# A change to a kernel

A Trainium2 kernel in raw Bass. Each change is traced through the code before it is run; then its result is given, and at the end why.

## The inputs

From the reference program:

~~~python
kernel_name = 'mk_flamingo_gated_d1_seqx_r4_4e5f4d'
~~~

The reference program's inputs, by name, type and shape:

~~~text
x: float32 [8, 256, 512]
ctx_2048: float32 [8, 256, 512]
mask_BxS2_bk0: bool [8, 256]
g_xattn: float32 [1]
g_ffn: float32 [1]
L0_ffn_w_router: float32 [8, 512]
L0_ffn_w_gate: float32 [8, 192, 512]
L0_ffn_w_up: float32 [8, 192, 512]
L0_ffn_w_down: float32 [8, 512, 192]
~~~

## The kernel

This version passes the check below. Parts that the changes do not touch are left out, as marked.

~~~python
import concourse.bass as bass
from concourse import mybir
from concourse.alu_op_type import AluOpType as ALU
from contextlib import ExitStack, nullcontext
B, S, D = 8, 256, 512
T = B * S
E, I = 8, 192
NTK = 16
NT = 39
NTP = 40
NF = 2 * T // 128
KC = 4
DW = 520
NB = 5
ROWS = T + 128 * NB
NU = 5 * E
# ... lines 17 to 22 left out
RB = 6
AHEAD = 12
SCALE = float(D) ** -0.5
def flamingo(nc, x, ctxn, ctxt, mask, gates, wr, wgu, wd1, wd2, cst, cstb, out):
# ... lines 27 to 33 left out
    x2s = nc.dram_tensor("x2s", [ROWS, DW], fp32, kind="Internal").ap()
    ctx = ExitStack()
    with ctx:
        def sb(name, shape, dt=fp32, where=None):
            return (where or ctx).enter_context(nc.sbuf_tensor(name, shape, dt))
        def pb(name):
            return ctx.enter_context(nc.psum_tensor(name, [128, 512], fp32))
        def sem(name):
            return ctx.enter_context(nc.semaphore(name))
        WGh = sb("WGh", [128, E, KC, 2 * I], f32r)
        WGl = sb("WGl", [128, E, KC, 2 * I], f32r)
        WD1h = sb("WD1h", [128, E, D], f32r)
        WD1l = sb("WD1l", [128, E, D], f32r)
        WD2 = sb("WD2", [128, E, D], f32r)
        WGhf = WGh[:].rearrange("p e k c -> p (e k c)")
        WGlf = WGl[:].rearrange("p e k c -> p (e k c)")
        CS = sb("CS", [128, 525])
        ident = CS[:, 0:128]
# ... lines 52 to 63 left out
        ones64 = CS[:, 382:446]
        CB = sb("CB", [128, 272], bf16)
        tri = CB[:, 0:128]
        onesb = CB[:, 128:256]
        idb = CB[:, 256:264]
        ebr = CB[:, 264:272]
        WR = sb("WR", [128, KC, E])
        rs1 = sb("rs1", [128, 16])
        rs2 = sb("rs2", [128, 16])
        nb1 = sb("nb1", [128, 16])
        nb2 = sb("nb2", [128, 16])
        mv1 = sb("mv1", [128, 16, 2])
# ... lines 76 to 79 left out
        rinv = sb("rinv", [128, 16])
        GB = sb("GB", [128, 10])
        comb = sb("comb", [128, 16, E])
        Rn = sb("Rn", [128, 9, E], bf16)
        Rt = sb("Rt", [128, E], bf16)
        MS = sb("MS", [128, 8, 2, E], bf16)
        IXI = sb("IXI", [128, NTP], i32)
        ER = sb("ER", [1, NTP], i32)
        TF = sb("TF", [1, 39])
        TW = sb("TW", [1, 39])
        TN = sb("TN", [1, 3], i32)
        LN = sb("LN", [1, 1], i32)
# ... lines 92 to 112 stand in the diff
        gv = sb("gv", [B, 10], where=a)
        mx = sb("mx", [128, 2, 8], where=a)
        ix = sb("ix", [128, 2, 8], u32, where=a)
        dd = sb("dd", [128, 2, 1], where=a)
        e2 = sb("e2", [128, 2, 1], where=a)
        den = sb("den", [128, 2, 1], where=a)
        cc = sb("cc", [128, 2, 2], where=a)
        OH = sb("OH", [128, 2, 2, E], where=a)
        pc = sb("pc", [128, 2, 2, E], where=a)
        pr = sb("pr", [128, 2, 2, E], where=a)
# ... lines 123 to 125 left out
        nti = sb("nti", [128, E], i32, where=a)
        ntf = sb("ntf", [128, E], where=a)
        pn = sb("pn", [128, 2, E], where=a)
# ... lines 129 to 132 left out
        selE = sb("selE", [128, NTP, E], bf16, where=a)
# ... lines 134 to 139 left out
        XG = sb("XG", [128, NX, DW], where=b_)
        XTh = sb("XTh", [128, 2, KC, 128], f32r, where=b_)
        XTl = sb("XTl", [128, 2, KC, 128], f32r, where=b_)
        SG = sb("SG", [128, 2, I], where=b_)
        H = sb("H", [128, 2, 256], where=b_)
        HTh = sb("HTh", [128, 2, 2, 128], f32r, where=b_)
        HTl = sb("HTl", [128, 2, 2, 128], f32r, where=b_)
        EJ = sb("EJ", [128, NTP, E], where=b_)
        cj8 = sb("cj8", [128, 2, E], where=b_)
# ... lines 149 to 158 stand in the diff
        s_x = [sem(f"s_xb{i}") for i in range(NXT)]
        s_ct = [sem(f"s_ct{i}") for i in range(2)]
        s_cx = [sem(f"s_cx{i}") for i in range(2)]
        s_ws = [sem(f"s_ws{i}") for i in range(NST)]
        s_z = sem("s_z")
        s_zd = sem("s_zd")
        s_d = sem("s_d")
        s_gt = sem("s_gt")
        s_gv = sem("s_gv")
        s_gb = sem("s_gb")
        s_gbc = sem("s_gbc")
        s_mb = sem("s_mb")
# ... lines 171 to 176 left out
        s_xt = sem("s_xt")
        s_sc = sem("s_sc")
        s_mx = sem("s_mx")
        s_ex = sem("s_ex")
        s_tp = sem("s_tp")
        s_pt = sem("s_pt")
        s_pv = sem("s_pv")
        s_x2 = sem("s_x2")
# ... lines 185 to 193 stand in the diff
        s_ms = sem("s_ms")
        s_rn = sem("s_rn")
        s_ms0 = sem("s_ms0")
        s_cum = sem("s_cum")
        s_cr = sem("s_cr")
        s_cb = sem("s_cb")
        s_oh = sem("s_oh")
# ... lines 201 to 206 left out
        s_cnt = sem("s_cnt")
# ... lines 208 to 231 left out
        block = ctx.enter_context(nc.Block())
# ... lines 233 to 244 left out
        STEPS = NTK + 9
# ... lines 246 to 250 left out
        @block.sync
        def _(sp):
            def loadx(k):
                if k >= NXT:
                    sp.wait_ge(s_so[(k - NXT) % 4], 16 * ((k - NXT) // 4 + 1))
                    sp.wait_ge(s_y2, k - NXT + 1)
                sp.dma_start(X[:, k % NXT, :], x[k // 2][:, k % 2, :]).then_inc(s_x[k % NXT], 16)
# ... lines 258 to 268 stand in the diff
                if part(u)[1] == 4 and u >= 10:
                    sp.wait_ge(s_wl, 5 * part(u)[0] - 5)
                sp.dma_start(wunit(u)[1], wunit(u)[0]).then_inc(s_ws[u % NST], 16)
            loadx(0)
            sp.dma_start(CS[:, :], cst).then_inc(s_c, 16)
# ... lines 274 to 284 stand in the diff
            for u in units(1):
                loadw(u)
            for k in range(4, NXT):
                loadx(k)
            sp.wait_ge(s_z, 1)
            for i in range(NB):
                r = slice(T + 128 * i, T + 128 * i + 128)
                sp.dma_start(x2s[r, :], Z).then_inc(s_zd, 16)
                sp.dma_start(out[r, :], Z[:, 0:D]).then_inc(s_zd, 16)
            for s in range(STEPS + 2):
# ... lines 295 to 298 left out
                if NXT <= s + 3 < NTK:
# ... lines 300 to 302 left out
                if s == NTK + 3:
                    for u in range(NUA, NU):
                        loadw(u)
                k = s - 4
                if 0 <= k < NTK:
                    sp.wait_ge(s_y2, k + 1)
                    sp.dma_start(rows(x2s, k)[:, 0:D], Y2[:, k % 2, :]).then_inc(s_sy[k % 2], 16)
                k = s - 3
# ... lines 311 to 318 stand in the diff
        @block.gpsimd
        def _(pool):
            pool.memset(Z, 0.0).then_inc(s_z, 1)
            pool.wait_ge(s_c, 16)
            last = [None]
            def settle():
                if last[0]:
                    pool.wait_ge(*last[0])
            def rstd(mv, k, rs, s_in, s_out):
                last[0] = (s_out, k + 1)
                pool.wait_ge(s_in, k + 1)
                pool.tensor_tensor(out=rs[:, k:k + 1], in0=mv[:, k, 1:2], in1=mhalf, op=ALU.pow).then_inc(s_out, 1)
            def lo(u):
# ... lines 332 to 337 left out
                pool.tensor_tensor(out=low, in0=raw[p], in1=hi[p].bitcast(fp32), op=ALU.subtract).then_inc(s_wl, 1)
                last[0] = (s_wl, u + 1)
                if half:
                    settle()
            rstd(mv1, 0, rs1, s_st1, s_rs1)
            rstd(mv1, 1, rs1, s_st1, s_rs1)
            for s in range(STEPS):
                if s != NTK + 2:
                    for u in units(s - 1)[0:1]:
                        lo(u)
                if 0 <= s - 3 < NTK:
                    rstd(mv2, s - 3, rs2, s_st2, s_rs2)
                for u in units(s - 1)[0 if s == NTK + 2 else 1:]:
                    lo(u)
                if s + 2 < NTK:
                    rstd(mv1, s + 2, rs1, s_st1, s_rs1)
# ... lines 354 to 379 left out
            for j in range(NT):
                with lives(pool, live, j):
# ... lines 382 to 384 left out
                    pool.indirect_dma_start(out=out, out_offset=bass.IndirectOffsetOnAxis(ap=IXI[:, j:j + 1], axis=0),
                                            in_=YT[:, j % NB, :], in_offset=None, compute_op=ALU.add)\
# ... lines 387 to 399 left out
        def _(act):
            act.wait_ge(s_m, 32)
            act.activation(gt[:, :], gr[:, :], ACT.Tanh).then_inc(s_gt, 1)
            def ev1(k):
# ... lines 404 to 406 left out
                act.activation(XLT[:, k % 2, :, :], A0[:, :].rearrange("p (k c) -> p k c", k=KC), ACT.Copy)\
                    .then_inc(s_xt, 1)
            def exp(k):
                act.wait_ge(s_mx, k + 1)
                if k >= 2:
                    act.wait_ge(s_tp, k - 1)
                act.activation(P[:, k % 2, :], SC[k % 2][:, 0:S], ACT.Exp, bias=nmx[:, k:k + 1], scale=SCALE,
                               accum_out=rsum[:, k:k + 1]).then_inc(s_ex, 1)
            def evp(k):
# ... lines 416 to 429 stand in the diff
                    act.wait_ge(s_t1, k)
                act.activation(XL[:, :], X[:, k % NXT, :], ACT.Identity, bias=nb1[:, k:k + 1],
                               scale=rs1[:, k:k + 1]).then_inc(s_xl, 1)
            def x2ln(k):
                act.wait_ge(s_nb2, k + 1)
# ... lines 435 to 441 stand in the diff
            def hi(u):
                act.wait_ge(s_ws[u % NST], 16 * (u // NST + 1))
# ... lines 444 to 459 stand in the diff
                    act.activation(e2[:, :, :], dd[:, :, :], ACT.Exp).then_inc(s_e2, 1)
                if 0 <= s - 3 < NTK:
                    x2ln(s - 3)
                if 0 <= s - 1 < NTK:
                    exp(s - 1)
                for u in units(s):
                    hi(u)
            act.activation(rsum[:, 0:1], rinv[:, 0:1], ACT.Silu)
            act.wait_ge(s_ejp, 1)
            act.wait_ge(s_ixi, 1)
            act.activation(EJ[:, :, :], PL[:, 0:NTP * E].rearrange("p (j e) -> p j e", e=E), ACT.Copy,
                           scale=GB[:, 8:9])\
                .then_inc(s_ej, 1)
            def xhi(j):
# ... lines 474 to 476 left out
                act.activation(XTh[:, j % 2, :, :], (A0, A1)[j % 2][:, :].rearrange("p (k c) -> p k c", k=KC),
                               ACT.Copy).then_inc(s_xh, 1)
            def silu(j):
# ... lines 480 to 482 left out
                act.activation(SG[:, j % 2, :], SC[j % 2][:, 0:I], ACT.Silu).then_inc(s_sg, 1)
            def hhi(j):
# ... lines 485 to 487 left out
                act.activation(HTh[:, j % 2, :, :], (PC, PTB)[j % 2][:, 0:256].rearrange("p (k c) -> p k c", k=2),
                               ACT.Copy).then_inc(s_hh, 1)
            def yev(j):
# ... lines 491 to 494 left out
                act.activation(YT[:, j % NB, :], (PO, PL)[j % 2][:, :], ACT.Copy, scale=cj[:, j % 4:j % 4 + 1])\
# ... lines 496 to 514 left out
        def _(dve):
# ... lines 516 to 520 left out
            dve.memset(MS[:, :, :, :], 0.0).then_inc(s_ms0, 1)
            dve.memset(Rn[:, 0, :], 0.0).then_inc(s_rn, 1)
            dve.memset(mb[:, :], 0.0)
            link(dve.memset(gv[:, :], 0.0))
            def mark(ins):
                chain[0] += 1
                ins.then_inc(s_d, 1)
                return chain[0]
            def need(n):
                dve.wait_ge(s_d, n)
            def stats(src, mv, k, s_out):
                n = mark(dve.bn_stats(st[:, k % 2, :], src))
                yield
                need(n)
                n = mark(dve.bn_aggr(mv[:, k, :], st[:, k % 2, :]))
                yield
                need(n)
                dve.tensor_scalar(mv[:, k, 1:2], mv[:, k, 1:2], EPS, None, ALU.add).then_inc(s_out, 1)
                yield
            def st1(k):
                dve.wait_ge(s_x[k % NXT], 16 * (k // NXT + 1))
                yield from stats(X[:, k % NXT, :], mv1, k, s_st1)
            def nbias(mv, rs, nb, k, s_in, s_out):
                dve.wait_ge(s_in, k + 1)
                dve.tensor_scalar(nb[:, k:k + 1], mv[:, k, 0:1], rs[:, k:k + 1], -1.0, ALU.mult, ALU.mult)\
                    .then_inc(s_out, 1)
                yield
            def rowmax(k):
# ... lines 549 to 554 stand in the diff
            done = {}
            def norm(k):
                if k == 0:
                    dve.wait_ge(s_gb, 1)
                    dve.tensor_copy(GB[:, :], PC[:, 0:10]).then_inc(s_gbc, 1)
                    dve.wait_ge(s_gbc, 1)
                dve.wait_ge(s_ex, k + 1)
                n = mark(dve.reciprocal(rinv[:, k:k + 1], rsum[:, k:k + 1]))
                yield
                need(n)
                n = mark(dve.tensor_tensor(rinv[:, k:k + 1], rinv[:, k:k + 1], GB[:, k // 2:k // 2 + 1], ALU.mult))
                done[k] = n
                yield
            def x2(k):
# ... lines 569 to 594 stand in the diff
                n = mark(dve.tensor_tensor(OH[:, :, :, :], io8,
                                           ix[:, :, 0:2].unsqueeze(3).to_broadcast([128, 2, 2, E]), ALU.is_equal))
                yield
                need(n)
                dve.tensor_tensor(MS[:, b, :, :], OH[:, :, 0, :], OH[:, :, 1, :], ALU.add).then_inc(s_ms, 1)
                yield
                if b >= RB:
                    return
                dve.wait_ge(s_ms, b + 1)
                dve.wait_ge(s_rn, b + 1)
                n = mark(dve.tensor_tensor(Rt[:, :], Rn[:, b, :], MS[:, b, 0, :], ALU.add))
                yield
                need(n)
                dve.tensor_tensor(Rn[:, b + 1, :], Rt[:, :], MS[:, b, 1, :], ALU.add).then_inc(s_rn, 1)
                yield
            def slots(b):
                dve.wait_ge(s_cum, b + 1)
                dve.tensor_tensor(pr[:, :, :, :], OH[:, :, :, :],
                                  PC[:, 0:16].rearrange("p (i e) -> p i e", i=2).unsqueeze(2)
                                  .to_broadcast([128, 2, 2, E]), ALU.mult).then_inc(s_cr, 1)
                yield
                dve.wait_ge(s_cr, b + 1)
                n = mark(dve.reduce_sum(sl[:, :, :], pr[:, :, :, :], AX.X))
                yield
                need(n)
                n = mark(dve.tensor_scalar(Qi[:, :, :], sl[:, :, :], 1.0 / 128, -0.49609375, ALU.mult, ALU.add))
                yield
                need(n)
                n = mark(dve.scalar_tensor_tensor(out=rr[:, :, :], in0=Qi[:, :, :], scalar=-128.0, in1=sl[:, :, :],
                                                  op0=ALU.mult, op1=ALU.add))
                yield
                if b:
                    dve.wait_ge(s_tab, b)
                dve.tensor_tensor(TA[:, :, :], io128.unsqueeze(1).to_broadcast([128, 4, 128]),
                                  Qi[:, :, :].rearrange("p i k -> p (i k)").unsqueeze(2).to_broadcast([128, 4, 128]),
                                  ALU.is_equal)
                yield
                need(n)
                for i in range(2):
                    for k in range(2):
                        dve.tensor_scalar(TB[:, 2 * i + k, :], io128, rr[:, i, k:k + 1],
                                          tv[:, 2 * b + i:2 * b + i + 1], ALU.is_equal, ALU.mult).then_inc(s_oh, 1)
                        yield
            def coefs(b):
                dve.wait_ge(s_e2, b + 1)
                n = mark(dve.tensor_scalar(den[:, :, :], e2[:, :, :], 1.0, None, ALU.add))
                yield
                need(n)
                n = mark(dve.reciprocal(cc[:, :, 0:1], den[:, :, :]))
                yield
                need(n)
                n = mark(dve.tensor_tensor(cc[:, :, 1:2], cc[:, :, 0:1], e2[:, :, :], ALU.mult))
                yield
                need(n)
                n = mark(dve.tensor_tensor(pc[:, :, :, :], OH[:, :, :, :],
                                           cc[:, :, :].unsqueeze(3).to_broadcast([128, 2, 2, E]), ALU.mult))
                yield
                need(n)
                dve.tensor_tensor(comb[:, 2 * b:2 * b + 2, :], pc[:, :, 0, :], pc[:, :, 1, :], ALU.add)\
                    .then_inc(s_cb, 1)
# ... lines 655 to 661 stand in the diff
                yield
                need(n)
                n = mark(dve.tensor_tensor(pn[:, :, :], lte, ntf[:, :].unsqueeze(1).to_broadcast([128, 2, E]),
                                           ALU.mult))
                yield
                need(n)
                n = mark(dve.reduce_sum(sv[:, :], pn[:, :, :], AX.X))
                yield
                need(n)
                n = mark(dve.tensor_scalar(bad[:, :], sv[:, 1:2], lq, 1000.0, ALU.is_le, ALU.mult))
                yield
                need(n)
                n = mark(dve.scalar_tensor_tensor(out=jq[:, :], in0=sv[:, 0:1], scalar=lq, in1=bad[:, :],
                                                  op0=ALU.add, op1=ALU.add))
                yield
                need(n)
                dve.tensor_scalar(sel[:, :], io40, jq[:, 0:1], None, ALU.is_equal).then_inc(s_sel, 1)
                yield
            def braid(p, q):
                for _ in p:
                    next(q, None)
                    yield
                yield from q
            def queue(*parts):
                for p in parts:
                    yield from p
            side = []
            def weave(main, every):
                def step():
                    while side:
                        if next(side[0], side) is not side:
                            return
                        side.pop(0)
                wait = 0
                for _ in main:
# ... lines 697 to 699 left out
                while every > 1 and side:
                    step()
            for _ in st1(0):
                pass
            dve.wait_ge(s_c, 16)
            dve.wait_ge(s_m, 32)
            link(dve.tensor_scalar(mbf, mrow[:, :], 1e30, -1e30, ALU.mult, ALU.add))
# ... lines 707 to 720 stand in the diff
                    main.append(st1(s + 2))
                if 0 <= s - 3 < NTK:
                    main.append(nbias(mv2, rs2, nb2, s - 3, s_rs2, s_nb2))
                if 0 <= s - 1 < NTK:
                    main.append(rowmax(s - 1))
                if s + 2 < NTK:
# ... lines 727 to 743 stand in the diff
            dve.tensor_tensor(selE[:, :, :], sel[:, :].unsqueeze(2).to_broadcast([128, NTP, E]),
                              eq8.unsqueeze(1).to_broadcast([128, NTP, E]), ALU.mult).then_inc(s_sel, 1)
            dve.wait_ge(s_tab, B)
            dve.tensor_copy(Tsb[:, :], PTB[:, 0:128]).then_inc(s_sel, 1)
            dve.wait_ge(s_ixp, 1)
            link(dve.scalar_tensor_tensor(out=zz, in0=PC[:, 0:NTP], scalar=0.0, in1=padr, op0=ALU.is_equal,
                                          op1=ALU.mult))
            dve.scalar_tensor_tensor(out=IXI[:, :], in0=PC[:, 0:NTP], scalar=float(T), in1=zz,
                                     op0=ALU.add, op1=ALU.add).then_inc(s_ixi, 1)
            dve.wait_ge(s_erp, 1)
            dve.tensor_copy(ER[:, :], PO[0:1, 0:NTP]).then_inc(s_er, 1)
            dve.wait_ge(s_er, 1)
            link(dve.tensor_tensor(TF[:, :], ER[:, 1:40], ER[:, 0:39], ALU.not_equal))
            link(dve.tensor_tensor(TW[:, :], TF[:, :], bit[0:1, :], ALU.mult))
# ... lines 758 to 762 left out
            def xlo(j):
                dve.wait_ge(s_xh, j + 1)
                dve.tensor_tensor(XTl[:, j % 2, :, :], (A0, A1)[j % 2][:, :].rearrange("p (k c) -> p k c", k=KC),
                                  XTh[:, j % 2, :, :].bitcast(fp32), ALU.subtract).then_inc(s_xlo, 1)
            def mul(j):
# ... lines 768 to 770 left out
                dve.tensor_tensor(H[:, j % 2, 0:I], SG[:, j % 2, :], SC[j % 2][:, I:2 * I], ALU.mult)
                dve.tensor_tensor(H[:, j % 2, I:256], SG[:, j % 2, 128:I], SC[j % 2][:, I + 128:2 * I], ALU.mult)\
                    .then_inc(s_h, 1)
            def hlo(j):
                dve.wait_ge(s_hh, j + 1)
                dve.tensor_tensor(HTl[:, j % 2, :, :],
                                  (PC, PTB)[j % 2][:, 0:256].rearrange("p (k c) -> p k c", k=2),
                                  HTh[:, j % 2, :, :].bitcast(fp32), ALU.subtract).then_inc(s_hl, 1)
            def coef(j):
                if j >= 4:
                    dve.wait_ge(s_y, j - 3)
                link(dve.tensor_tensor(cj8[:, j % 2, :], XG[:, j % NX, D:DW], EJ[:, j, :], ALU.mult))
# ... lines 783 to 796 left out
        def _(pe):
            def warm(n, m=CB[:, 0:128]):
                for _ in range(n):
                    pe.matmul(S0[:, 0:128], m, m, start=True, stop=True)
            def t1(k):
                pe.wait_ge(s_xl, k + 1)
                if k:
                    pe.wait_ge(s_xt, k)
                for c in range(KC):
                    m = pe.transpose(A0[:, 128 * c:128 * c + 128], XL[:, 128 * c:128 * c + 128], ident)
# ... lines 807 to 814 stand in the diff
                b = k // 2
# ... lines 816 to 825 stand in the diff
                b = k // 2
                pe.wait_ge(s_pt, k + 1)
# ... lines 828 to 853 stand in the diff
                    pe.wait_ge(s_cr, b)
                else:
                    pe.wait_ge(s_gbc, 1)
                pe.wait_ge(s_rn, min(b, RB) + 1)
                for i in range(2):
                    o = PC[:, 8 * i:8 * i + 8]
                    pe.matmul(o, tri, MS[:, b, i, :], start=True, stop=False)
                    pe.matmul(o, onesb, ebr, start=False, stop=False)
                    for t in range(2 * RB, 2 * b) if b > RB else ():
                        pe.matmul(o, onesb, MS[:, t // 2, t % 2, :], start=False, stop=False)
                    if i:
                        pe.matmul(o, onesb, MS[:, b, 0, :], start=False, stop=False)
                    m = pe.matmul(o, onesb, Rn[:, min(b, RB), :], start=False, stop=True)
                m.then_inc(s_cum, 1)
            def tab(b):
                for n in range(4):
                    pe.wait_ge(s_oh, 4 * b + n + 1)
                    m = pe.matmul(PTB[:, 0:128], TA[:, n, :], TB[:, n, :], start=(b == 0 and n == 0),
                                  stop=(b == B - 1 and n == 3))
                m.then_inc(s_tab, 1)
            zeros = MS[:, :, :, :].rearrange("p b i e -> p (b i e)")
            pe.wait_ge(s_ms0, 1)
            pe.wait_ge(s_c, 16)
            for s in range(STEPS):
# ... lines 878 to 889 stand in the diff
                    pe.wait_ge(s_gv, 1)
# ... lines 891 to 924 stand in the diff
                .then_inc(s_ejp, 1)
            warm(32)
            pe.wait_ge(s_er, 1)
            pe.wait_ge(s_wl, NUA)
            pe.wait_ge(s_ixi, 1)
            def expert(j):
                return pe.value_load(ER[0:1, j:j + 1], min_val=0, max_val=E - 1)
            def tx(j):
# ... lines 933 to 935 left out
                for c in range(KC):
                    m = pe.transpose((A0, A1)[j % 2][:, 128 * c:128 * c + 128],
                                     XG[:, j % NX, 128 * c:128 * c + 128], ident)
                m.then_inc(s_tx, 1)
            def gu(j, e):
                if j >= 2:
                    pe.wait_ge(s_h, j - 1)
                o = SC[j % 2][:, 0:2 * I]
                pe.wait_ge(s_xh, j + 1)
                for c in range(KC):
# ... lines 946 to 948 left out
                for c in range(KC):
                    m = pe.matmul(o, XTl[:, j % 2, c, :], WGh[:, bass.ds(e, 1), c, :], start=False, stop=(c == KC - 1))
                m.then_inc(s_gu, 1)
            def th(j):
# ... lines 953 to 955 left out
                o = (PC, PTB)[j % 2]
                for c in range(2):
                    m = pe.transpose(o[:, 128 * c:128 * c + 128], H[:, j % 2, 128 * c:128 * c + 128], ident)
                m.then_inc(s_th, 1)
            def down(j, e):
                o = (PO, PL)[j % 2][:, :]
                if j >= 2:
                    pe.wait_ge(s_y, j - 1)
                elif j == 1:
# ... lines 965 to 975 left out
            for j in range(NT):
                with lives(pe, live, j):
                    if j == NTK:
# ... lines 979 to 1014 left out
def kernel(**inputs):
# ... lines 1016 to 1019 left out
    x = np.ascontiguousarray(g["x"].reshape(B, 128, 2, D))
    ctx = g["ctx_2048"].reshape(B, 128, 2, D)
    ctxn = np.ascontiguousarray(ctx)
    ctxt = np.ascontiguousarray(ctx.reshape(B, 128, 2, KC, 128).transpose(0, 4, 3, 2, 1).reshape(B, 128, KC, S))
# ... lines 1024 to 1026 left out
    wr = np.ascontiguousarray(g["L0_ffn_w_router"].reshape(E, KC, 128).transpose(2, 1, 0))
    wgu = np.concatenate([g["L0_ffn_w_gate"], g["L0_ffn_w_up"]], axis=1)
    wgu = wgu.reshape(E, 2 * I, KC, 128).transpose(3, 0, 2, 1).reshape(128, 24, 512)
# ... lines 1030 to 1039 left out
    arrays = {
        "x": x, "ctxn": ctxn, "ctxt": ctxt, "mask": mask.reshape(B, S), "gates": gates, "wr": wr,
# ... lines 1042 to 1045 left out
    for name, v in arrays.items():
        feed[f"in_{name}"] = v
        args.append(nc.dram_tensor(f"in_{name}", v.shape, mybir.dt.from_np(v.dtype), kind="ExternalInput").ap())
    args.append(nc.dram_tensor("out_0", (ROWS, D), mybir.dt.float32, kind="ExternalOutput").ap())
    flamingo(nc, *args)
    r = run_bass_kernel_spmd(nc, [feed], core_ids=[0])
    return r.results[0]["out_0"][0:T].reshape(B, S, D)
~~~

## The check

Each version is built for the chip and then run in the instruction-level simulator with its race detector on. The run must end, and the outputs must be finite and agree with the reference within bounds. A version can fail by a data race, a semaphore race, a deadlock, NaN or inf, wrong values, a read of memory that it has not written, or a refusal by the build. The simulator fills memory that was never written with NaN and refuses most reads of bytes that still belong to an earlier tile.

## Change 1, to the kernel above

~~~diff
--- before.py
+++ after.py
@@ -92,21 +92,22 @@
         lnf = sb("lnf", [1, 1])
         a = ExitStack()
         X = sb("X", [128, NXT, D], where=a)
-        CT = sb("CT", [128, 2, KC, S], where=a)
-        CX = sb("CX", [128, 2, 2, D], where=a)
+        CT = sb("CT", [128, 2, KC, S + E], where=a)
+        CX = sb("CX", [128, 2, 2, DW], where=a)
         XL = sb("XL", [128, D], where=a)
         XLT = sb("XLT", [128, 2, KC, 128], where=a)
         P = sb("P", [128, 2, S], where=a)
         PT = sb("PT", [128, 2, 2, 128], where=a)
         Y2 = sb("Y2", [128, 2, D], where=a)
-        Y2T = sb("Y2T", [128, KC, 128], where=a)
+        XW = sb("XW", [128, NTK, E], where=a)
+        LG = sb("LG", [128, NTK, E], where=a)
         WS = sb("WS", [128, 2, 512], where=a)
         TA = sb("TA", [128, 4, 128], f32r, where=a)
         TB = sb("TB", [128, 4, 128], f32r, where=a)
         Z = Y2[:].rearrange("p i d -> p (i d)")[:, 0:DW]
         mrow = sb("mrow", [B, S], mybir.dt.uint8, where=a)
         mbf = P[0:B, 0, :]
-        mb = sb("mb", [128, S], bf16, where=a)
+        mb = sb("mb", [128, S + E], bf16, where=a)
         gr = sb("gr", [B, 2], where=a)
         gt = sb("gt", [B, 2], where=a)
         va = sb("va", [B, 1], where=a)
@@ -149,10 +150,17 @@
         cj = sb("cj", [128, 4], where=b_)
         YT = sb("YT", [128, NB, D], where=b_)
         b_.close()
-        A0, A1, S0, S1, PO, PL, PC, PTB = [pb(n) for n in ("A0", "A1", "S0", "S1", "PO", "PL", "PC", "PTB")]
+        A0, A1, S0, S1 = [pb(n) for n in ("A0", "A1", "S0", "S1")]
+        PV = ctx.enter_context(nc.psum_tensor("PV", [128, 1024], fp32))
+        PO, PL = PV[:, 0:512], PV[:, 512:1024]
+        PC, PTB = pb("PC"), pb("PTB")
         SC = [S0, S1]
-        def LG(b):
-            return PL if b < B - 1 else A0
+        HV = DW // 2
+        V0 = 512 - HV
+        CW = [PC[:, 64 + 16 * i:80 + 16 * i] for i in range(2)]
+        WM = PC[:, 96:104]
+        CN = PC[:, 40:48]
+        TP = [A1[:, 0:256], A1[:, 256:512]]
         s_c = sem("s_c")
         s_m = sem("s_m")
         s_cb2 = sem("s_cb2")
@@ -185,9 +193,12 @@
         s_st2 = sem("s_st2")
         s_rs2 = sem("s_rs2")
         s_y2 = sem("s_y2")
-        s_t2 = sem("s_t2")
-        s_y2t = sem("s_y2t")
-        s_rt = sem("s_rt")
+        s_wm = sem("s_wm")
+        s_xw = sem("s_xw")
+        s_lg = sem("s_lg")
+        s_wrc = sem("s_wrc")
+        s_cwp = sem("s_cwp")
+        s_cw = sem("s_cw")
         s_lc = sem("s_lc")
         s_dd = sem("s_dd")
         s_e2 = sem("s_e2")
@@ -258,11 +269,11 @@
             def loadct(b):
                 if b >= 2:
                     sp.wait_ge(s_sc, 2 * (b - 1))
-                sp.dma_start(CT[:, b % 2, :, :], ctxt[b]).then_inc(s_ct[b % 2], 16)
+                sp.dma_start(CT[:, b % 2, :, 0:S], ctxt[b]).then_inc(s_ct[b % 2], 16)
             def loadcx(b):
                 if b >= 2:
                     sp.wait_ge(s_pv, 2 * (b - 1))
-                sp.dma_start(CX[:, b % 2, :, :], ctxn[b]).then_inc(s_cx[b % 2], 16)
+                sp.dma_start(CX[:, b % 2, :, 0:D], ctxn[b]).then_inc(s_cx[b % 2], 16)
             def rows(to, k):
                 return to[k // 2 * S:(k // 2 + 1) * S, :].rearrange("(p i) d -> p i d", i=2)[:, k % 2, :]
             def loadw(u):
@@ -274,11 +285,11 @@
             sp.dma_start(mrow[:], mask).then_inc(s_m, 16)
             sp.dma_start(gr[:, :], gates).then_inc(s_m, 16)
             sp.dma_start(CB[:, :], cstb).then_inc(s_cb2, 16)
+            sp.dma_start(WR[:, :, :], wr).then_inc(s_cb2, 16)
             loadx(1)
             loadct(0)
             loadcx(0)
             loadx(2)
-            sp.dma_start(WR[:, :, :], wr).then_inc(s_cb2, 16)
             loadx(3)
             loadct(1)
             loadcx(1)
@@ -311,8 +322,8 @@
                 if 0 <= k < NTK:
                     sp.wait_ge(s_x2, k + 1)
                     sp.dma_start(rows(out, k), X[:, k % NXT, :]).then_inc(s_so[k % 4], 16)
-                if s >= 9 and s % 2 == 1 and (s - 9) // 2 < B:
-                    b = (s - 9) // 2
+                if s >= 8 and s % 2 == 0 and (s - 8) // 2 < B:
+                    b = (s - 8) // 2
                     sp.wait_ge(s_cb, b + 1)
                     sp.dma_start(x2s[b * S:(b + 1) * S, D:DW].rearrange("(p i) d -> p i d", i=2),
                                  comb[:, 2 * b:2 * b + 2, :]).then_inc(s_scb, 16)
@@ -416,14 +427,8 @@
                 act.wait_ge(s_tp, k + 1)
                 if k >= 2:
                     act.wait_ge(s_pv, k - 1)
-                act.activation(PT[:, k % 2, :, :], SC[k % 2][:, 256:512].rearrange("p (k c) -> p k c", k=2),
+                act.activation(PT[:, k % 2, :, :], TP[k % 2].rearrange("p (k c) -> p k c", k=2),
                                ACT.Copy).then_inc(s_pt, 1)
-            def ev2(k):
-                act.wait_ge(s_t2, k + 1)
-                if k >= 1:
-                    act.wait_ge(s_rt, k)
-                act.activation(Y2T[:, :, :], A1[:, :].rearrange("p (k c) -> p k c", k=KC), ACT.Copy)\
-                    .then_inc(s_y2t, 1)
             def xln(k):
                 act.wait_ge(s_nb1, k + 1)
                 if k:
@@ -435,7 +440,6 @@
                 if k == 0:
                     act.wait_ge(s_zd, 32 * NB)
                 if k >= 2:
-                    act.wait_ge(s_t2, k - 1)
                     act.wait_ge(s_sy[k % 2], 16 * (k // 2))
                 act.activation(Y2[:, k % 2, :], X[:, k % NXT, :], ACT.Identity, bias=nb2[:, k:k + 1],
                                scale=rs2[:, k:k + 1]).then_inc(s_y2, 1)
@@ -444,16 +448,14 @@
                 act.activation(wunit(u)[2], wunit(u)[1], ACT.Copy).then_inc(s_wh, 1)
             xln(0)
             for s in range(STEPS):
-                if 0 <= s - 4 < NTK:
-                    ev2(s - 4)
                 if s < NTK:
                     ev1(s)
                 if s + 1 < NTK:
                     xln(s + 1)
                 if 0 <= s - 2 < NTK:
                     evp(s - 2)
-                if s >= 7 and s % 2 == 1 and (s - 7) // 2 < B:
-                    b = (s - 7) // 2
+                if s == 2 * B + 3 or s >= 6 and s % 2 == 0 and (s - 6) // 2 < B - 1:
+                    b = (s - 5) // 2
                     act.wait_ge(s_dd, b + 1)
                     if b:
                         act.wait_ge(s_cb, b)
@@ -549,6 +551,9 @@
                 dve.wait_ge(s_sc, k + 1)
                 n = mark(dve.reduce_max(nmx[:, k:k + 1], SC[k % 2][:, 0:S], AX.X))
                 yield
+                dve.tensor_scalar(XW[:, k, :], SC[k % 2][:, S:S + E], mv1[:, k, 1:2], rs1[:, k:k + 1],
+                                  ALU.mult, ALU.mult).then_inc(s_xw, 1)
+                yield
                 need(n)
                 dve.tensor_scalar(nmx[:, k:k + 1], nmx[:, k:k + 1], -SCALE, None, ALU.mult).then_inc(s_mx, 1)
                 yield
@@ -569,26 +574,35 @@
                 need(done[k])
                 dve.wait_ge(s_pv, k + 1)
                 xt = X[:, k % NXT, :]
-                dve.scalar_tensor_tensor(out=xt, in0=PO[:, :], scalar=rinv[:, k:k + 1], in1=xt,
+                dve.wait_ge(s_xw, k + 1)
+                dve.scalar_tensor_tensor(out=LG[:, k, :], in0=PV[:, V0 + D:V0 + DW], scalar=rinv[:, k:k + 1],
+                                         in1=XW[:, k, :], op0=ALU.mult, op1=ALU.add).then_inc(s_lg, 1)
+                dve.scalar_tensor_tensor(out=xt, in0=PV[:, V0:V0 + D], scalar=rinv[:, k:k + 1], in1=xt,
                                          op0=ALU.mult, op1=ALU.add).then_inc(s_x2, 1)
                 yield
                 dve.wait_ge(s_x2, k + 1)
                 yield from stats(xt, mv2, k, s_st2)
             def top2(b):
-                dve.wait_ge(s_rt, 2 * b + 2)
+                dve.wait_ge(s_lg, 2 * b + 2)
                 for i in range(2):
-                    n = mark(dve.max(out=mx[:, i, :], in_=LG(b)[:, 8 * i:8 * i + 8]))
+                    n = mark(dve.max(out=mx[:, i, :], in_=LG[:, 2 * b + i, :]))
                     yield
                 need(n)
                 for i in range(2):
-                    last = dve.max_index(out=ix[:, i, :], in_max=mx[:, i, :], in_values=LG(b)[:, 8 * i:8 * i + 8])
+                    last = dve.max_index(out=ix[:, i, :], in_max=mx[:, i, :], in_values=LG[:, 2 * b + i, :])
                     if i == 0:
                         yield
                 last.then_inc(s_lc, 1)
                 yield
+            def gap(b):
                 if b:
                     dve.wait_ge(s_e2, b)
-                dve.tensor_tensor(dd[:, :, :], mx[:, :, 1:2], mx[:, :, 0:1], ALU.subtract).then_inc(s_dd, 1)
+                n = mark(dve.tensor_tensor(dd[:, :, :], mx[:, :, 1:2], mx[:, :, 0:1], ALU.subtract))
+                yield
+                need(n)
+                dve.wait_ge(s_rs2, 2 * b + 2)
+                dve.tensor_tensor(dd[:, :, :], dd[:, :, :], rs2[:, 2 * b:2 * b + 2].unsqueeze(2), ALU.mult)\
+                    .then_inc(s_dd, 1)
                 yield
             def ranks(b):
                 dve.wait_ge(s_lc, b + 1)
@@ -655,7 +669,7 @@
                 yield
             def tiles():
                 dve.wait_ge(s_cnt, 1)
-                n = mark(dve.tensor_scalar(nti[:, :], PL[:, 0:8], 1.0 / 128, 0.49609375, ALU.mult, ALU.add))
+                n = mark(dve.tensor_scalar(nti[:, :], CN, 1.0 / 128, 0.49609375, ALU.mult, ALU.add))
                 yield
                 need(n)
                 n = mark(dve.tensor_copy(ntf[:, :], nti[:, :]))
@@ -707,14 +721,26 @@
             for _ in nbias(mv1, rs1, nb1, 0, s_rs1, s_nb1):
                 pass
             link(dve.tensor_reduce(va[:, :], mrow[:, :], AX.X, ALU.max))
-            dve.tensor_scalar(mb[0:B, :], mbf, va[:, 0:1], None, ALU.mult).then_inc(s_mb, 1)
+            dve.tensor_scalar(mb[0:B, 0:S], mbf, va[:, 0:1], None, ALU.mult).then_inc(s_mb, 1)
             dve.wait_ge(s_gt, 1)
             link(dve.tensor_scalar(gv[:, 0:8], ident[0:B, 0:B], va[:, 0:1], gt[:, 0:1], ALU.mult, ALU.mult))
             dve.tensor_scalar(gv[:, 8:9], ident[0:B, 0:1], gt[:, 1:2], None, ALU.mult).then_inc(s_gv, 1)
+            dve.wait_ge(s_wm, 1)
+            for i in range(2):
+                dve.scalar_tensor_tensor(out=CT[:, i, :, S:S + E], in0=WM.unsqueeze(1).to_broadcast([128, KC, E]),
+                                         scalar=-1.0 / D, in1=WR[:, :, :], op0=ALU.mult, op1=ALU.add)\
+                    .then_inc(s_wrc, 1)
             for _ in queue(st1(1), nbias(mv1, rs1, nb1, 1, s_rs1, s_nb1)):
                 pass
+            def cwcopy(b):
+                dve.wait_ge(s_cwp, b + 1)
+                dve.tensor_copy(CX[:, b % 2, :, D:DW], CW[b % 2].rearrange("p (i e) -> p i e", i=2))\
+                    .then_inc(s_cw, 1)
+                yield
             for s in range(STEPS):
                 main = []
+                if s >= 2 and s % 2 == 0 and (s - 2) // 2 < B:
+                    main.append(cwcopy((s - 2) // 2))
                 if 0 <= s - 3 < NTK:
                     main.append(x2(s - 3))
                 if s + 2 < NTK:
@@ -727,17 +753,17 @@
                     main.append(nbias(mv1, rs1, nb1, s + 2, s_rs1, s_nb1))
                 if 0 <= s - 1 < NTK:
                     main.append(norm(s - 1))
-                if s >= 6 and s % 2 == 0 and (s - 6) // 2 < B - 1:
-                    side.append(top2((s - 6) // 2))
-                if s >= 8 and s % 2 == 0 and (s - 8) // 2 < B and s != 2 * B + 4:
-                    side.append(slots((s - 8) // 2))
-                if s >= 6 and s % 2 == 0 and (s - 6) // 2 < B - 1:
-                    side.append(ranks((s - 6) // 2))
+                if s >= 5 and s % 2 == 1 and (s - 5) // 2 < B:
+                    side.append(top2((s - 5) // 2))
+                    side.append(ranks((s - 5) // 2))
+                    side.append(gap((s - 5) // 2))
+                    if (s - 5) // 2 == B - 1:
+                        side.append(coefs(B - 1))
+                if s >= 6 and s % 2 == 0 and (s - 6) // 2 < B:
+                    side.append(slots((s - 6) // 2))
+                    if (s - 6) // 2 < B - 1:
+                        side.append(coefs((s - 6) // 2))
                 if s == 2 * B + 4:
-                    side.append(braid(slots(B - 2), queue(top2(B - 1), braid(ranks(B - 1), coefs(B - 1)))))
-                if s >= 7 and s % 2 == 1 and (s - 7) // 2 < B - 1:
-                    side.append(coefs((s - 7) // 2))
-                if s == 2 * B + 6:
                     side[:] = [braid(queue(*side), tiles())]
                 weave(queue(*main), (s >= NTK) + (s >= NTK + 3))
             dve.wait_ge(s_sel, 1)
@@ -807,8 +833,10 @@
                 m.then_inc(s_t1, 1)
             def tp(k):
                 pe.wait_ge(s_ex, k + 1)
+                if k >= 2:
+                    pe.wait_ge(s_pt, k - 1)
                 for c in range(2):
-                    m = pe.transpose(SC[k % 2][:, 256 + 128 * c:384 + 128 * c],
+                    m = pe.transpose(TP[k % 2][:, 128 * c:128 * c + 128],
                                      P[:, k % 2, 128 * c:128 * c + 128], ident)
                 m.then_inc(s_tp, 1)
             def score(k):
@@ -816,10 +844,12 @@
                 pe.wait_ge(s_xt, k + 1)
                 pe.wait_ge(s_ct[b % 2], 16 * (b // 2 + 1))
                 if k >= 2:
-                    pe.wait_ge(s_pt, k - 1)
-                pe.matmul(SC[k % 2][:, 0:S], idb[:, b:b + 1].to_broadcast([128, 128]), mb[:, :], start=True, stop=False)
+                    pe.wait_ge(s_ex, k - 1)
+                    pe.wait_ge(s_xw, k - 1)
+                o = SC[k % 2][:, 0:S + E]
+                pe.matmul(o, idb[:, b:b + 1].to_broadcast([128, 128]), mb[:, :], start=True, stop=False)
                 for c in range(KC):
-                    m = pe.matmul(SC[k % 2][:, 0:S], XLT[:, k % 2, c, :], CT[:, b % 2, c, :],
+                    m = pe.matmul(o, XLT[:, k % 2, c, :], CT[:, b % 2, c, :],
                                   start=False, stop=(c == KC - 1))
                 m.then_inc(s_sc, 1)
             def pv(k):
@@ -828,26 +858,20 @@
                 pe.wait_ge(s_cx[b % 2], 16 * (b // 2 + 1))
                 if k:
                     pe.wait_ge(s_x2, k)
-                for c in range(2):
-                    m = pe.matmul(PO[:, :], PT[:, k % 2, c, :], CX[:, b % 2, c, :], start=(c == 0), stop=(c == 1))
+                pe.wait_ge(s_cw, b + 1)
+                for h in range(2):
+                    for c in range(2):
+                        m = pe.matmul(PV[:, V0 + HV * h:V0 + HV * h + HV], PT[:, k % 2, c, :],
+                                      CX[:, b % 2, c, HV * h:HV * h + HV], start=(c == 0), stop=(c == 1))
                 m.then_inc(s_pv, 1)
-            def t2(k):
-                pe.wait_ge(s_y2, k + 1)
-                if k:
-                    pe.wait_ge(s_y2t, k)
-                for c in range(KC):
-                    m = pe.transpose(A1[:, 128 * c:128 * c + 128], Y2[:, k % 2, 128 * c:128 * c + 128], ident)
-                m.then_inc(s_t2, 1)
-            def rt(k):
-                pe.wait_ge(s_y2t, k + 1)
-                b, i = k // 2, k % 2
-                if b == B - 1:
-                    pe.wait_ge(s_xt, NTK)
-                elif i == 0 and b:
-                    pe.wait_ge(s_lc, b)
-                for c in range(KC):
-                    m = pe.matmul(LG(b)[:, 8 * i:8 * i + 8], Y2T[:, c, :], WR[:, c, :], start=(c == 0), stop=(c == KC - 1))
-                m.then_inc(s_rt, 1)
+            def cxw(b):
+                if b >= 2:
+                    pe.wait_ge(s_cw, b - 1)
+                for i in range(2):
+                    for c in range(KC):
+                        m = pe.matmul(CW[b % 2][:, E * i:E * i + E], CT[:, b % 2, c, 128 * i:128 * i + 128],
+                                      CT[:, b % 2, c, S:S + E], start=(c == 0), stop=(c == KC - 1))
+                m.then_inc(s_cwp, 1)
             def cum(b):
                 pe.wait_ge(s_ms, b + 1)
                 if b:
@@ -878,12 +902,17 @@
                 if s < NTK:
                     t1(s)
                 if s == 0:
+                    pe.wait_ge(s_cb2, 32)
+                    for c in range(KC):
+                        m = pe.matmul(WM, ones64[:, 0:1].to_broadcast([128, 128]), WR[:, c, :], start=(c == 0),
+                                      stop=(c == KC - 1))
+                    m.then_inc(s_wm, 1)
                     warm(20, zeros)
                 if 0 <= s - 2 < NTK:
                     tp(s - 2)
                 if s == 1:
-                    pe.wait_ge(s_cb2, 32)
                     pe.wait_ge(s_mb, 1)
+                    pe.wait_ge(s_wrc, 2)
                 if 0 <= s - 1 < NTK:
                     score(s - 1)
                 if s == 1:
@@ -891,34 +920,25 @@
                     for h in range(2):
                         m = pe.matmul(PC[64 * h:64 * h + 64, 0:10], ones64[0:B, :], gv[:, :], start=True, stop=True)
                     m.then_inc(s_gb, 1)
-                late = s >= NTK
-                if late and 0 <= s - 2 < NTK:
+                if s % 2 == 1 and s // 2 < B:
+                    cxw(s // 2)
+                if 0 <= s - 2 < NTK:
                     pv(s - 2)
                 if s == NTK + 2:
                     pe.wait_ge(s_pt, NTK)
                     warm(15)
-                if 0 <= s - 4 < NTK:
-                    rt(s - 4)
-                if s == NTK + 3:
-                    cum((s - 7) // 2)
-                if not late and 0 <= s - 2 < NTK:
-                    pv(s - 2)
-                if 0 <= s - 3 < NTK:
-                    t2(s - 3)
-                if s >= 7 and s % 2 == 1 and (s - 7) // 2 < B and s != NTK + 3:
-                    cum((s - 7) // 2)
-                if s == 2 * B + 5:
-                    pe.wait_ge(s_ms, B)
-                    pe.wait_ge(s_lc, B - 1)
+                if s >= 5 and s % 2 == 1 and (s - 5) // 2 < B:
+                    cum((s - 5) // 2)
+                if s == 2 * B + 3:
                     for t in range(2 * RB, 2 * B):
-                        pe.matmul(PL[:, 0:8], onesb, MS[:, t // 2, t % 2, :], start=(t == 2 * RB), stop=False)
-                    pe.matmul(PL[:, 0:8], onesb, Rn[:, RB, :], start=False, stop=True).then_inc(s_cnt, 1)
-                if s >= 9 and s % 2 == 1 and (s - 9) // 2 < B:
-                    if s == 2 * B + 7:
+                        pe.matmul(CN, onesb, MS[:, t // 2, t % 2, :], start=(t == 2 * RB), stop=False)
+                    pe.matmul(CN, onesb, Rn[:, RB, :], start=False, stop=True).then_inc(s_cnt, 1)
+                if s >= 6 and s % 2 == 0 and (s - 6) // 2 < B:
+                    if s == 2 * B + 4:
                         pe.wait_ge(s_sel, 1)
                         pe.wait_ge(s_x2, NTK)
                         pe.matmul(PO[0:1, 0:NTP], eq, sel[:, :], start=True, stop=True).then_inc(s_erp, 1)
-                    tab((s - 9) // 2)
+                    tab((s - 6) // 2)
             pe.wait_ge(s_sel, 3)
             pe.matmul(PC[:, 0:NTP], Tsb[:, :], sel[:, :], start=True, stop=True).then_inc(s_ixp, 1)
             pe.matmul(PL[:, 0:NTP * E], onesb, selE[:, :, :].rearrange("p j e -> p (j e)"), start=True, stop=True)\
~~~

### Trace

1. The hunks, in order.
- Buffers: CT gets 264 columns, CX gets 520, mb gets 264. Y2T goes; XW and LG (SBUF, [128,16,8]) come.
- PSUM: PV spans two banks. PO and PL become its halves. V0=252 and HV=260. CW (64:96), WM (96:104) and CN (40:48) lie in PC; TP is the two halves of A1.
- Semaphores: s_t2, s_y2t and s_rt go; s_wm, s_xw, s_lg, s_wrc, s_cwp and s_cw come.
- SP: DMA slices 0:S and 0:D, an earlier WR load, and the comb store at s=8,10,...
- ACT: evp reads TP, ev2 goes, x2ln loses its s_t2 wait, and e2 moves to s=6..18 and 19.
- DVE: XW in rowmax, LG in x2, top2 on LG, a new gap, CN in tiles, centred WR into CT, cwcopy, and new side scheduling.
- PE: WM, tp into A1, score 264 wide, pv in two halves, cxw, no t2 or rt, cum at s=2b+5, CN at s=19, tab at s=2b+6.

2. Space. CT adds 256 B, CX 128, mb 16, XW and LG 1024, and Y2T frees 2048. The total falls. The banks are A0, A1, S0, S1, PV (2), PC, PTB, which is eight.

3. Is the algebra right? WM sums WR over 128 partitions and four chunks, so the scalar -1/D gives the negated mean, provided ones64 holds ones (its fill is left out). SC[:,256:264] is XL@WRc. `mv1[:, k, 1:2]` holds var+eps, and times rs1 that is the standard deviation, so XW = x@WRc. LG adds rinv times P@CX@WRc, hence x2@WRc. Row means vanish and rs2 is positive, so top2 is unchanged; gap multiplies the difference by rs2. ctxt columns are i*128+p, which matches CX[p,i]. The values agree.

4. Are the added columns written? mb is memset in full, then 0:B,0:S is overwritten, and s_mb follows. CT 256:264 is written twice with s_wrc, and PE waits for 2 before score(0). CX 512:520 comes from cwcopy, and pv waits `s_cw, b + 1`. WR is covered by s_cb2 at 32, which needs both DMAs complete. These close.

5. Do operands fit the rules? pv h=0 writes PV 252:512 and h=1 writes 512:772, each inside one bank. LG reads 764:772, X reads 252:764. Each new DVE instruction has one PSUM tensor input; pointer scalars are fp32. The score output is 264 columns in one bank.

6. Can buffers be reloaded too early? loadct(b) waits s_sc 2b-2, which is score(2b-3) at PE step 2b-2. cxw(b-2) is at step 2b-3, earlier, and the Trainium skill's TensorE page says matmuls complete in program order. cwcopy(b) overwrites CX after s_cwp from cxw(b), which follows pv(2b-3) on PE. For b=2, pv(1) is at step 3 and cxw(2) at step 5. Closed.

7. A1: of s_pt, tp(k) waits only for k-1, so could evp(k-1) still be reading the other half of the bank? pv(k-1) sits at PE step k+1, before tp(k) at k+2, and waits s_pt k. At k=2, pv(1) demands s_pt>=2. The bank is quiet.

8. SC: score(k) waits s_ex k-1 and s_xw k-1. The maximum of k-2 precedes its exp, so all readers have ended. PV: pv(k) waits s_x2 k, incremented after the LG read on the in-order DVE.

9. Deadlock. At s=6 ACT waits s_dd 1. gap(0) is queued at DVE step 5 behind about eight side parts, while main has about fourteen yields, and norm(5), which needs exp(5), comes at the end of step 6. In the middle, at s=2b+4, slots and coefs add about fourteen parts, then ten more at 2b+5. This drains before norm(2b+5), if weave takes one per yield (its inner lines are left out). Last: e2(7) at s=19 waits on gap(7), queued at 19. cum(b) at 2b+5 needs ranks(b), queued the same step, and DVE needs score(2b+5) only at 2b+6. No cycle shows.

10. Buffers shared by side parts: OH of b-1 is read by slots and coefs queued before ranks(b). dd waits s_e2 b; e2 waits s_cb b. LG is indexed by k and never reused. Y2 has no PE reader left, so the lost s_t2 wait is covered by s_sy.

11. PC bank. At s=1 PE issues the gate matmul into PC[:,0:10] with s_gb, then `cxw(0)`, whose wait on s_cw applies only from b=2. It writes PC[:,64:80]. DVE in norm(0) waits s_gb 1 and does `tensor_copy(GB[:, :], PC[:, 0:10])`. PE waits s_gbc only in cum(0) at s=5. Does anything put cxw(0) after that copy or before it? The copy waits neither s_cwp nor anything later on PE than score(0) and the gate matmul; s_cwp is waited by cwcopy(0) at DVE step 2. Nothing orders the two. The bytes are disjoint, the bank and quadrants are the same.

12. The same in the middle: at s=7, cxw(3) needs only s_cw 2, then cum(1) follows. DVE cwcopy(3) waits s_cwp 4 and reads PC 96-column territory (CW[1], 80:96) while cum(1) writes PC[:,0:16] as soon as s_ms 2, s_cr 1 and s_rn 2 hold. None of these depends on cwcopy(3). slots(0), reading PC[:,0:16] at DVE step 6, is likewise unordered with cxw(3). Last: at s=19 CN goes into PC 40:48 right after cum(7), whose s_cum lets slots(7) read PC.

13. Correction to step 12: CW[1] is PC 80:96, and WM alone starts at 96. The finding stands. The Trainium skill's PSUM page says a TensorE write and a VectorE access to one bank and quadrant at once raise a collision whatever the columns, and to guard by bank. Before the change every bank had one use at a time: score waited s_pt although the transposed half was other bytes.

14. Forecast. Values, space and waits by bytes hold. The met-first risk is the unguarded sharing of bank PC, from the GB copy beside cxw(0) onwards through each batch. Whether the detector judges by bank or by bytes leaves real doubt; by the bank rule this fails as a conflict.

Verdict before the run: it fails with a data race (chance of passing: 47 in 100).

### Result

The version failed with a data race.

~~~text
PsumBankConflict: PSUM bank conflict (core 0): DVE READ(PC) and the earlier PE WRITE(PC) both use PSUM bank 6, partitions 0-31, and nothing orders them: the earlier instruction is PE instruction #47 and engine DVE is only synchronized with PE instructions through #39.
Prior Instruction I-3728 :  PE Matmult out=[dt.float32@PC_set+72:[[512, 128], [1, 8]]] in=[dt.float32@CT_set+1048:[[2112, 128], [1, 8]], dt.float32@CT_set+920:[[2112, 128], [1, 128]]] start_tensor_calc=False stop_tensor_calc=True tile_size=(128, 128) tile_position=(0, 0)  update:S[s_cwp]++1
Current Instruction I-2286 : DVE TensorCopy wait:S[s_gb]>=1 out=[dt.float32@GB_set:[[10, 128], [1, 10]]] in=[dt.float32@PC_set:[[512, 128], [1, 10]]]  update:S[s_gbc]++1
~~~

## Trying a fix

Step 11 found this: PE #47 is the last `cxw(0)` matmul, at PC+72, and DVE's `tensor_copy` into GB waits only `s_gb`, which reaches PE #39. Step 12 names the later pairs, so `cxw`, `cum` and CN each need the preceding DVE read of their bank finished.

~~~diff
--- before.py
+++ after.py
@@ -160,5 +160,5 @@
         CW = [PC[:, 64 + 16 * i:80 + 16 * i] for i in range(2)]
         WM = PC[:, 96:104]
-        CN = PC[:, 40:48]
+        CN = PL[:, 0:8]
         TP = [A1[:, 0:256], A1[:, 256:512]]
         s_c = sem("s_c")
@@ -866,6 +866,10 @@
                 m.then_inc(s_pv, 1)
             def cxw(b):
-                if b >= 2:
-                    pe.wait_ge(s_cw, b - 1)
+                if b:
+                    pe.wait_ge(s_cw, b)
+                else:
+                    pe.wait_ge(s_gbc, 1)
+                if b >= 3:
+                    pe.wait_ge(s_cr, b - 2)
                 for i in range(2):
                     for c in range(KC):
@@ -874,4 +878,5 @@
                 m.then_inc(s_cwp, 1)
             def cum(b):
+                pe.wait_ge(s_cw, min(b + 3, B))
                 pe.wait_ge(s_ms, b + 1)
                 if b:
@@ -931,4 +936,5 @@
                     cum((s - 5) // 2)
                 if s == 2 * B + 3:
+                    pe.wait_ge(s_x2, NTK)
                     for t in range(2 * RB, 2 * B):
                         pe.matmul(CN, onesb, MS[:, t // 2, t % 2, :], start=(t == 2 * RB), stop=False)
~~~

PE now enters bank PC only after the GB copy, the previous `cwcopy` or the previous `slots` read. CN moves to PL, free after x2(15), so it no longer meets slots(7). The new risk is deadlock: `cum(b)` at PE step 2b+5 waits for `cwcopy(b+2)`, first in DVE step 2b+6, while DVE step 2b+5 needs only pv(2b+2) and score(2b+4), both already issued. The left-out lines of `weave` and of the buffer hand-over remain uncertain. Chance of passing: 80 in 100.

The patched version passed the check.

The run confirms a clean check with all four hunks together; none was tested alone, and the patched version was not run on a chip. It cures the fault by real waits. Up to b = 5 `cum(b)` waits for the next DVE step. That `cum(b)` waits for `cwcopy(b+2)` is false for b = 6 and 7: `min(b + 3, B)` is 8 there, which is `cwcopy(7)` in DVE step 16. From b = 3 the new `s_cw` wait in `cxw` repeats that of `cum(b-3)`. "PE now enters bank PC only after" three reads is false: WM waits for none, the gate matmul for `s_wrc`. "DVE step 2b+5 needs only pv(2b+2) and score(2b+4)" is false: `norm(2b+4)` also needs `tp(2b+2)`, through `exp(2b+4)`.

## Why change 1 failed

The deciding rule is in the message: DVE and PE both use one PSUM bank and the same partitions, and nothing orders them. The Trainium skill's PSUM page gives the rule for the chip: a TensorE write overlapping a VectorE read in one bank and quadrant raises `PSUM_COLLISION` and can return wrong data, even at disjoint columns. A chip would be harmed when the two overlap in time. The kernel before the change had no `cxw`, and `cum(0)` waited on `s_gbc`.

The trace in hindsight. Step 11 decided it, naming exactly the reported pair. Step 5, "Each new DVE instruction has one PSUM tensor input", is false: the new multiply in `gap` has none, so the true bound is at most one. Step 12, "reads PC 96-column territory", is false: `CW[1]` is PC 80:96, as step 13 corrects. The result settles step 14's doubt: the checker judges by bank.

The further PC pairs of step 12 (`cwcopy(3)` with `cum(1)`, `slots(0)` with `cxw(3)`, CN with `slots(7)`) were not reached by the failing run. The patched version orders the first two by `s_cw` and `s_cr` and moves CN to PL. That `slots(0)` is unordered with `cxw(3)` is not shown: `tp(5)`, ahead of `cxw(3)` on PE, waits on `s_ex` 6, which needs `rowmax(5)` in DVE step 6, and the left-out lines of `weave` decide whether the `slots(0)` read is issued before it.

Step 9 rested on the left-out lines of `weave`, and step 3 on the left-out fill of `ones64`.

To carry over. When a change puts a new matmul output into spare columns of a PSUM bank already in use, list every read and write by other engines in that bank and the same 32-partition quadrants. Check that waits, directly or through a chain, order each against the new write, even where the columns are disjoint.
